# A change to a kernel

A Trainium2 kernel in Tile for eight cores. Each change is traced through the code before it is run; then its result is given, and at the end why.

## The inputs

From the reference program:

~~~python
kernel_name = 'mk_recurrent_d1_jaxref_r4_57a778'
~~~

The reference program's inputs, by name, type and shape, before any split over the cores:

~~~text
L0_attn_x: bfloat16 [16, 512, 256]
L0_attn_ln0_w: bfloat16 [256]
L0_attn_ln0_b: bfloat16 [256]
L0_attn_ln1_w: bfloat16 [256]
L0_attn_ln1_b: bfloat16 [256]
L0_attn_ln2_w: bfloat16 [256]
L0_attn_ln2_b: bfloat16 [256]
L0_attn_time_decay: bfloat16 [256]
L0_attn_time_first: bfloat16 [256]
L0_attn_tmk: bfloat16 [256]
L0_attn_tmv: bfloat16 [256]
L0_attn_tmr: bfloat16 [256]
L0_attn_Wk: bfloat16 [256, 256]
L0_attn_Wv: bfloat16 [256, 256]
L0_attn_Wr: bfloat16 [256, 256]
L0_attn_Wo: bfloat16 [256, 256]
L0_attn_cmk: bfloat16 [256]
L0_attn_cmr: bfloat16 [256]
L0_attn_Wfk: bfloat16 [1024, 256]
L0_attn_Wfr: bfloat16 [256, 256]
L0_attn_Wfv: bfloat16 [256, 1024]
L0_ffn_Wg: bfloat16 [256, 8]
L0_ffn_W1: bfloat16 [8, 256, 512]
L0_ffn_W2: bfloat16 [8, 512, 256]
~~~

## The kernel

This version passes the check below.

~~~python
import concourse.bass as bass
import concourse.tile as tile
from concourse import mybir
from concourse.masks import make_identity
from concourse.kernels.custom_comms.mesh import tile_mesh_allgather_device, tile_mesh_alltoall_device
F32 = mybir.dt.float32
BF = mybir.dt.bfloat16
I32 = mybir.dt.int32
A = mybir.AluOpType
ACT = mybir.ActivationFunctionType
AX = mybir.AxisListType
ET = mybir.EngineType
GROUPS = [list(range(8))]
EPS = 1e-5
CAP = 256
VA = ["ln1_w", "ln1_b", "tmk", "tmv", "tmr", "time_decay", "time_first"]
VB = ["ln2_w", "ln2_b", "cmk", "cmr"]
def input_shard_spec():
    return {"L0_attn_x": (("core_a", "core_b", "hbm"), None, None)}
def kernel(tc: tile.TileContext, ins: dict, outs: list) -> None:
    nc = tc.nc
    T, S = nc.tensor, nc.scalar
    V, G = nc.vector, nc.gpsimd
    out = outs[0]
    x_d = ins["L0_attn_x"][:].flatten_outer_dims()
    zbuf = nc.dram_tensor("zslots", [8 * CAP, 256], BF)
    ybuf = nc.dram_tensor("yslots", [8 * CAP, 256], BF)
    with tc.tile_pool(name="cst", bufs=1) as cst, tc.tile_pool(name="big", bufs=1) as big, \
            tc.tile_pool(name="wk", bufs=2) as wk, tc.tile_pool(name="sm", bufs=1) as sm, \
            tc.tile_pool(name="ps", bufs=2, space=bass.MemoryType.PSUM) as ps, \
            tc.tile_pool(name="pm", bufs=5, space=bass.MemoryType.PSUM) as pm, \
            tc.tile_pool(name="pq", bufs=1, space=bass.MemoryType.PSUM) as pq:
        S.preload_act_table_set("natural_log_exp_and_others")
        x_sb = big.tile([128, 8, 256], BF, name="x_sb")
        xv = x_d.rearrange("(i p) c -> p i c", p=128)
        nc.sync.dma_start(out=x_sb[:, 0:4, :], in_=xv[:, 0:4, :])
        nc.sync.dma_start(out=x_sb[:, 4:8, :], in_=xv[:, 4:8, :])
        ident = cst.tile([128, 128], BF, name="ident")
        make_identity(nc, ident[:])
        wg = cst.tile([128, 2, 8], BF, name="wg")
        vrA = cst.tile([14, 128], BF, name="vrA")
        vrB = cst.tile([8, 128], BF, name="vrB")
        for i, n in enumerate(VA[:4]):
            nc.scalar.dma_start(out=vrA[2 * i:2 * i + 2, :], in_=ins["L0_attn_" + n][:].rearrange("(h p) -> h p", p=128))
        nc.sync.dma_start(out=wg[:], in_=ins["L0_ffn_Wg"][:].rearrange("(h p) e -> p h e", p=128))
        l0 = cst.tile([128, 512], BF, name="l0")
        for i, n in enumerate(VA[4:]):
            nc.sync.dma_start(out=vrA[8 + 2 * i:10 + 2 * i, :], in_=ins["L0_attn_" + n][:].rearrange("(h p) -> h p", p=128))
        nc.sync.dma_start(out=l0[:, 0:256], in_=ins["L0_attn_ln0_w"][:].rearrange("(o c) -> o c", o=1).broadcast_to([128, 256]))
        nc.sync.dma_start(out=l0[:, 256:512], in_=ins["L0_attn_ln0_b"][:].rearrange("(o c) -> o c", o=1).broadcast_to([128, 256]))
        nat = {}
        for n in ["Wk", "Wv", "Wr", "Wo", "Wfr"]:
            nat[n] = cst.tile([128, 2, 256], BF, name="nat" + n)
            nc.sync.dma_start(out=nat[n][:], in_=ins["L0_attn_" + n][:].rearrange("(h p) c -> p h c", p=128))
        natfk = big.tile([128, 8, 256], BF, name="zs")
        nc.sync.dma_start(out=natfk[:], in_=ins["L0_attn_Wfk"][:].rearrange("(h p) c -> p h c", p=128))
        natfv = big.tile([128, 2, 1024], BF, name="ys")
        nc.sync.dma_start(out=natfv[:], in_=ins["L0_attn_Wfv"][:].rearrange("(h p) c -> p h c", p=128))
        zero = cst.tile([128, 256], BF, name="zero")
        V.memset(zero[:], 0.0)
        nc.sync.dma_start(out=zbuf[:].rearrange("(p i) c -> p i c", p=128), in_=zero[:].unsqueeze(1).broadcast_to([128, 8 * CAP // 128, 256]))
        w1 = cst.tile([128, 16, 512], BF, name="w1")
        w2 = cst.tile([128, 32, 256], BF, name="w2")
        ones_bf = cst.tile([128, 128], BF, name="ones_bf")
        V.memset(ones_bf[:], 1.0)
        c40 = cst.tile([128, 1], F32, name="c40")
        V.memset(c40[:], 40.0)
        mhalf = cst.tile([128, 8], F32, name="mhalf")
        V.memset(mhalf[:], -0.5)
        exps = cst.tile([128, 8], F32, name="exps")
        for j in range(8):
            V.memset(exps[:, j:j + 1], 2.0 ** (-28 + 4 * j) if j < 7 else 4.0)
        steps = cst.tile([128, 10], F32, name="steps")
        for r_ in range(10):
            V.memset(steps[:, r_:r_ + 1], 8.0 ** -r_)
        idf = cst.tile([128, 128], F32, name="idf")
        make_identity(nc, idf[:])
        iot = cst.tile([128, 8], F32, name="iot")
        G.iota(iot[:], [[1, 8]], base=0, channel_multiplier=0, allow_small_or_imprecise_dtypes=True)
        gm = cst.tile([128, 8], F32, name="gm")
        G.memset(gm[:], 1.0)
        G.affine_select(gm[:], gm[:], [[-16, 8]], A.is_ge, 0.0, base=0, channel_multiplier=1)
        G.affine_select(gm[:], gm[:], [[16, 8]], A.is_ge, 0.0, base=15, channel_multiplier=-1)
        for i, n in enumerate(VB):
            G.dma_start(out=vrB[2 * i:2 * i + 2, :], in_=ins["L0_attn_" + n][:].rearrange("(h p) -> h p", p=128))
        srep = big.tile([128, 8, 8, 16], F32, name="kf1")
        G.tensor_copy(srep[:], idf[:].rearrange("p (j s) -> p s j", s=8).unsqueeze(2).broadcast_to([128, 8, 8, 16]))
        hT = big.tile([128, 2, 2, 514], BF, name="hTa")
        G.memset(hT[:, :, :, 0:2], 0.0)
        h2T = big.tile([128, 2, 2, 514], BF, name="hTb")
        G.memset(h2T[:, :, :, 0:2], 0.0)
        utri = cst.tile([128, 128], BF, name="utri")
        G.memset(utri[:], 1.0)
        G.affine_select(utri[:], utri[:], [[1, 128]], A.is_gt, 0.0, base=0, channel_multiplier=-1)
        hotp = cst.tile([128, 8, 18], BF, name="hotp")
        G.memset(hotp[:], 0.0)
        hot = hotp[:, :, 9:17]
        y = big.tile([128, 8, 256], BF, name="y")
        pps, aas, bbs = [], [], []
        for k in range(2):
            pps.append(cst.tile([128, 513], F32, name="pp%d" % k))
            aas.append(cst.tile([128, 514], BF, name="aa%d" % k))
            bbs.append(cst.tile([128, 514], BF, name="bb%d" % k))
            G.memset(pps[k][:, 0:1], -1e38)
            G.memset(aas[k][:, 0:1], 0.0)
            G.memset(bbs[k][:, 0:1], 0.0)
        def stats(src, lo_, n, mean, var):
            st = sm.tile([128, n, 6], F32, name="st%d" % n)
            for i in range(n):
                V.bn_stats(st[:, i, :], src[:, lo_ + i, :])
                if i % 2:
                    yield
            me, mo = st[:, :, 1], st[:, :, 4]
            t = sm.tile([128, n], F32, name="st_t%d" % n)
            V.tensor_tensor(t[:], me, mo, A.subtract)
            V.tensor_tensor(var, st[:, :, 2], st[:, :, 5], A.add)
            V.tensor_tensor(mean, me, mo, A.add)
            V.tensor_tensor(t[:], t[:], t[:], A.mult)
            V.tensor_scalar(var, var, 1.0 / 256.0, EPS, A.mult, A.add)
            V.tensor_scalar(mean, mean, 0.5, None, A.mult)
            V.scalar_tensor_tensor(var, t[:], 0.25, var, A.mult, A.add)
        def rsq(dst, var):
            S.activation(dst, var, ACT.Ln)
            S.activation(dst, dst, ACT.Exp, scale=-0.5)
        def rsq_pool(dst, var):
            G.tensor_tensor(dst, var, mhalf[:, 0:4], A.pow)
        def run(g):
            for _ in g:
                pass
        def wTp(src):
            pt = ps.tile([128, 2, 256], BF, name="tp")
            for ch in range(2):
                for oh in range(2):
                    T.transpose(pt[:, ch, oh * 128:(oh + 1) * 128], src[:, oh, ch * 128:(ch + 1) * 128], ident[:])
            return pt
        def wT(n, mixer):
            pt = wTp(nat[n])
            res = cst.tile([128, 2, 2, 256], BF, name="T" + n)
            for ch in range(2):
                S.mul(res[:, 0, ch, :], pt[:, ch, :], col[mixer][ch])
                S.mul(res[:, 1, ch, :], pt[:, ch, :], ocol[mixer][ch])
            return res
        with tc.manual_schedule(engines={ET.PE, ET.Activation, ET.DVE, ET.Pool}):
            mean = cst.tile([128, 8], F32, name="mean")
            var = cst.tile([128, 8], F32, name="var")
            xT = big.tile([128, 2, 1024], BF, name="xT")
            for ch in range(2):
                pt = ps.tile([128, 1024], BF, name="tp")
                for i in range(8):
                    T.transpose(pt[:, i * 128:(i + 1) * 128], x_sb[:, i, ch * 128:(ch + 1) * 128], ident[:])
                S.copy(xT[:, ch, :], pt[:])
            run(stats(x_sb, 0, 8, mean[:], var[:]))
            r = cst.tile([128, 8], F32, name="r")
            rsq(r[:], var[:])
            plg = pm.tile([128, 9, 8], F32, name="mm")
            for ch in range(2):
                T.matmul(plg[:, 8, :], ones_bf[:], wg[:, ch, :], start=ch == 0, stop=ch == 1)
            for i in range(8):
                for ch in range(2):
                    T.matmul(plg[:, i, :], xT[:, ch, i * 128:(i + 1) * 128], wg[:, ch, :], start=ch == 0, stop=ch == 1)
            cs = sm.tile([128, 8], F32, name="cs")
            V.tensor_copy(cs[:], plg[:, 8, :])
            lg = sm.tile([128, 8, 8], F32, name="lg")
            B3 = [128, 8, 8]
            V.tensor_tensor(lg[:], mean[:].unsqueeze(2).broadcast_to(B3), cs[:].unsqueeze(1).broadcast_to(B3), A.mult)
            v2 = sm.tile([128, 8], F32, name="v2")
            V.tensor_scalar(v2[:], var[:], -EPS, None, A.add)
            V.tensor_tensor(lg[:], plg[:, 0:8, :], lg[:], A.subtract)
            V.tensor_tensor(lg[:], lg[:], r[:].unsqueeze(2).broadcast_to(B3), A.mult)
            V.tensor_tensor(v2[:], v2[:], r[:], A.mult)
            mx = sm.tile([128, 8], F32, name="mx")
            V.reduce_max(mx[:], lg[:], AX.X)
            V.tensor_tensor(v2[:], v2[:], r[:], A.mult)
            V.tensor_tensor(lg[:], lg[:], mx[:].unsqueeze(2).broadcast_to(B3), A.subtract)
            S.activation(lg[:], lg[:], ACT.Exp)
            V.tensor_scalar(v2[:], v2[:], EPS, None, A.add)
            r0 = cst.tile([128, 8], F32, name="r0")
            rsq(r0[:], v2[:])
            nmr = sm.tile([128, 8], F32, name="nmr")
            V.scalar_tensor_tensor(nmr[:], mean[:], -1.0, r[:], A.mult, A.mult)
            se = sm.tile([128, 8], F32, name="se")
            V.reduce_sum(se[:], lg[:], AX.X)
            V.reciprocal(se[:], se[:])
            pe = cst.tile([128, 8, 8], F32, name="pe")
            V.tensor_tensor(pe[:].rearrange("p e i -> p i e"), lg[:], se[:].unsqueeze(2).broadcast_to(B3), A.mult)
            V.tensor_tensor(r0[:], r0[:], r[:], A.mult)
            vals = cst.tile([128, 8, 8], F32, name="vals")
            tile_mesh_alltoall_device(tc, vals[:], pe[:], replica_groups=GROUPS)
            vc = cst.tile([128, 22], F32, name="vc")
            pv = pq.tile([128, 14], BF, name="sr")
            T.transpose(pv[:], vrA[:], ident[0:14, 0:14])
            V.tensor_copy(vc[:, 0:14], pv[:])
            col = {n: [vc[:, 2 * i + h:2 * i + h + 1] for h in range(2)] for i, n in enumerate(VA + VB)}
            om = cst.tile([128, 22], F32, name="om")
            V.tensor_scalar(om[:, 0:14], vc[:, 0:14], -1.0, 1.0, A.mult, A.add)
            ocol = {n: [om[:, 2 * i + h:2 * i + h + 1] for h in range(2)] for i, n in enumerate(VA + VB)}
            dec = cst.tile([128, 4], F32, name="dec")
            wcol = [dec[:, 2 + h:3 + h] for h in range(2)]
            ucol = col["time_first"]
            def consts2():
                ebase = cst.tile([128, 8], F32, name="ebase")
                V.tensor_scalar(ebase[:], iot[:], float(CAP), None, A.mult)
                iod = cst.tile([128, 8], F32, name="iod")
                V.tensor_scalar(iod[:], iot[:], -1.0, 8.0, A.mult, A.add)
                gidx = cst.tile([128, 1], F32, name="gidx")
                t8 = sm.tile([128, 8], F32, name="t8")
                V.tensor_scalar(t8[:], iot[:], 1.0, None, A.add)
                t8b = sm.tile([128, 8], F32, name="t8b")
                V.tensor_tensor(t8b[:], exps[:], gm[:], A.mult)
                V.tensor_tensor(t8[:], t8[:], gm[:], A.mult)
                thr0 = cst.tile([128, 1], F32, name="thr0")
                V.reduce_sum(thr0[:], t8b[:], AX.X)
                V.reduce_sum(gidx[:], t8[:], AX.X)
                return ebase, iod, gidx, thr0
            z = big.tile([128, 8, 256], BF, name="z")
            x0 = big.tile([128, 8, 256], BF, name="x0")
            def ln_T(src, b, wn, bn, dst, rsqf):
                m = sm.tile([128, 4], F32, name="m1")
                v = sm.tile([128, 4], F32, name="v1")
                yield from stats(src, 4 * b, 4, m[:], v[:])
                rr = sm.tile([128, 4], F32, name="r1")
                rsqf(rr[:], v[:])
                yield
                h = wk.tile([128, 4, 256], BF, name="hn")
                pt = ps.tile([128, 2, 512], BF, name="tp")
                for i in range(4):
                    V.tensor_scalar(h[:, i, :], src[:, 4 * b + i, :], m[:, i:i + 1], rr[:, i:i + 1], A.subtract, A.mult)
                    if i == 1:
                        yield
                for ch in range(2):
                    for i in range(4):
                        T.transpose(pt[:, ch, i * 128:(i + 1) * 128], h[:, i, ch * 128:(ch + 1) * 128], ident[:])
                    S.activation(dst[:, ch, b, 2:514], pt[:, ch, :], ACT.Identity, bias=col[bn][ch], scale=col[wn][ch])
                yield
            def ln1(b):
                zz = wk.tile([128, 4, 256], BF, name="hn")
                for i in range(4):
                    V.tensor_scalar(zz[:, i, :], x_sb[:, 4 * b + i, :], mean[:, 4 * b + i:4 * b + i + 1], r0[:, 4 * b + i:4 * b + i + 1], A.subtract, A.mult)
                    if i % 2:
                        yield
                V.tensor_tensor(zz[:], zz[:], l0[:, 0:256].unsqueeze(1).broadcast_to([128, 4, 256]), A.mult)
                yield
                V.tensor_tensor(x0[:, 4 * b:4 * b + 4, :], zz[:], l0[:, 256:512].unsqueeze(1).broadcast_to([128, 4, 256]), A.add)
                yield
                yield from ln_T(x0, b, "ln1_w", "ln1_b", hT, rsq)
            rw = big.tile([128, 2, 1024], BF, name="rw")
            x1 = x0
            xk2 = big.tile([128, 2, 2, 512], BF, name="xk2")
            kfs = [big.tile([128, 8, 512], BF, name="kf%d" % b) for b in range(2)]
            GR = [{} for _ in range(4)]
            def proj(W, b, oh):
                pk = pm.tile([128, 512], F32, name="mm")
                n = 0
                for which in range(2):
                    for ch in range(2):
                        T.matmul(pk[:], W[:, which, ch, oh * 128:(oh + 1) * 128], hT[:, ch, b, 2 - which:514 - which], start=n == 0, stop=n == 3)
                        n += 1
                return pk
            def P1(g):
                b, oh = g // 2, g % 2
                d = GR[g]
                pk, pvv, pr = proj(WkT, b, oh), proj(WvT, b, oh), proj(WrT, b, oh)
                pp = pps[g % 2]
                V.tensor_tensor_scan(pp[:, 1:513], wcol[oh].broadcast_to([128, 512]), pk[:], -1e38, A.add, A.max)
                vsb = wk.tile([128, 512], BF, name="vsb")
                S.copy(vsb[:], pvv[:])
                rc = wk.tile([128, 512], F32, name="rc")
                S.activation(rc[:], pr[:], ACT.Relu, bias=c40[:])
                er = wk.tile([128, 512], BF, name="er")
                S.activation(er[:], rc[:], ACT.Exp, scale=-1.0, bias=c40[:])
                G.tensor_scalar(er[:], er[:], 1.0, 1.0, A.add, A.mult)
                yield
                H = wk.tile([128, 512], BF, name="H")
                V.tensor_tensor(H[:], pk[:], pp[:, 0:512], A.subtract)
                yield
                mxx = wk.tile([128, 2, 512], BF, name="mxx")
                mnn = wk.tile([128, 2, 512], BF, name="mnn")
                V.tensor_scalar(mnn[:, 0, :], H[:], wcol[oh], 0.0, A.subtract, A.min)
                V.tensor_scalar(mnn[:, 1, :], H[:], ucol[oh], 0.0, A.add, A.min)
                ea = wk.tile([128, 2, 512], BF, name="ea")
                eb = wk.tile([128, 2, 512], BF, name="eb")
                S.activation(eb[:], mnn[:], ACT.Exp)
                yield
                V.tensor_scalar(mxx[:, 0, :], H[:], wcol[oh], 0.0, A.subtract, A.max)
                V.tensor_scalar(mxx[:, 1, :], H[:], ucol[oh], 0.0, A.add, A.max)
                S.activation(ea[:], mxx[:], ACT.Exp, scale=-1.0)
                Bv = wk.tile([128, 2, 512], BF, name="Bv")
                G.tensor_tensor(Bv[:, 0, :], eb[:, 0, :], vsb[:], A.mult)
                G.tensor_tensor(Bv[:, 1, :], eb[:, 1, :], vsb[:], A.mult)
                d.update(ea=ea, eb=eb, Bv=Bv, er=er)
                yield
            def P2(g):
                d = GR[g]
                ea, eb, Bv, er = d["ea"], d["eb"], d["Bv"], d["er"]
                aa, bb = aas[g % 2], bbs[g % 2]
                V.tensor_tensor_scan(bb[:, 1:513], ea[:, 0, :], eb[:, 0, :], 0.0, A.mult, A.add)
                yield
                den = wk.tile([128, 512], BF, name="den")
                V.tensor_tensor(den[:], bb[:, 0:512], ea[:, 1, :], A.mult)
                V.tensor_tensor(den[:], den[:], eb[:, 1, :], A.add)
                yield
                V.tensor_tensor(den[:], den[:], er[:], A.mult)
                ld = wk.tile([128, 512], F32, name="rc")
                S.activation(ld[:], den[:], ACT.Ln)
                S.activation(den[:], ld[:], ACT.Exp, scale=-1.0)
                V.tensor_tensor_scan(aa[:, 1:513], ea[:, 0, :], Bv[:, 0, :], 0.0, A.mult, A.add)
                yield
                num = wk.tile([128, 512], BF, name="num")
                V.tensor_tensor(num[:], aa[:, 0:512], ea[:, 1, :], A.mult)
                G.tensor_tensor(num[:], num[:], Bv[:, 1, :], A.add)
                d.update(num=num, den=den)
                yield
            def P3(g):
                b, oh = g // 2, g % 2
                d = GR[g]
                V.tensor_tensor(rw[:, oh, b * 512:(b + 1) * 512], d["num"][:], d["den"][:], A.mult)
            def post(b, rsqf):
                for i2 in range(2):
                    po = pm.tile([128, 2, 256], F32, name="mm")
                    ti = 4 * b + 2 * i2
                    for i in range(2):
                        for ch in range(2):
                            T.matmul(po[:, i, :], rw[:, ch, (ti + i) * 128:(ti + i + 1) * 128], WoT[:, ch, :], start=ch == 0, stop=ch == 1)
                    V.tensor_tensor(x1[:, ti:ti + 2, :], x0[:, ti:ti + 2, :], po[:], A.add)
                yield
                yield from ln_T(x1, b, "ln2_w", "ln2_b", h2T, rsqf)
            def mix2(b):
                for ch in range(2):
                    t1 = wk.tile([128, 512], BF, name="H")
                    V.tensor_scalar(t1[:], h2T[:, ch, b, 2:514], col["cmk"][ch], None, A.mult)
                    t2 = wk.tile([128, 512], BF, name="vsb")
                    V.tensor_scalar(t2[:], h2T[:, ch, b, 1:513], ocol["cmk"][ch], None, A.mult)
                    V.tensor_tensor(xk2[:, ch, b, :], t1[:], t2[:], A.add)
                    yield
            def cm1(b, sq):
                kf = kfs[b]
                for hb in range(8):
                    pk = pm.tile([128, 512], F32, name="mm")
                    for ch in range(2):
                        T.matmul(pk[:], WfkT[:, ch, hb * 128:(hb + 1) * 128], xk2[:, ch, b, :], start=ch == 0, stop=ch == 1)
                    S.activation(kf[:, hb, :], pk[:], ACT.Relu)
                    sq[hb % len(sq)].tensor_tensor(kf[:, hb, :], kf[:, hb, :], kf[:, hb, :], A.mult)
                    yield
            s_sb = big.tile([128, 8, 256], BF, name="s_sb")
            def cm2(b):
                kf = kfs[b]
                for i2 in range(2):
                    ti = 4 * b + 2 * i2
                    prk = pm.tile([128, 2, 256], F32, name="mm")
                    for i in range(2):
                        n = 0
                        for which in range(2):
                            for ch in range(2):
                                o_ = 2 - which + (2 * i2 + i) * 128
                                T.matmul(prk[:, i, :], h2T[:, ch, b, o_:o_ + 128], WfrT[:, which, ch, :], start=n == 0, stop=n == 3)
                                n += 1
                    thf = wk.tile([128, 2, 256], BF, name="num")
                    S.activation(thf[:], prk[:], ACT.Tanh, scale=0.5)
                    pkv = pm.tile([128, 2, 256], F32, name="mm")
                    for i in range(2):
                        for hb in range(8):
                            T.matmul(pkv[:, i, :], kf[:, hb, (2 * i2 + i) * 128:(2 * i2 + i + 1) * 128], WfvT[:, hb, :], start=hb == 0, stop=hb == 7)
                    t = wk.tile([128, 2, 256], BF, name="t")
                    V.scalar_tensor_tensor(t[:], thf[:], 1.0, pkv[:], A.add, A.mult)
                    V.tensor_tensor(t[:], t[:], x1[:, ti:ti + 2, :], A.add)
                    for i in range(2):
                        V.tensor_scalar(s_sb[:, ti + i, :], t[:, i, :], hg[:, ti + i:ti + i + 1], None, A.mult)
                    yield
            zs = big.tile([128, 16, 256], BF, name="zs")
            zsT = big.tile([128, 2, 2048], BF, name="zsT")
            ys = big.tile([128, 16, 256], BF, name="ys")
            def zT_(k):
                pt = ps.tile([128, 2, 512], BF, name="tp")
                for ch in range(2):
                    for i in range(4):
                        T.transpose(pt[:, ch, i * 128:(i + 1) * 128], zs[:, 4 * k + i, ch * 128:(ch + 1) * 128], ident[:])
                S.copy(zsT[:, :, k * 512:k * 512 + 512], pt[:])
            def moe1(e):
                gl = wk.tile([128, 4, 256], BF, name="gl")
                for fp in range(2):
                    ph = pm.tile([128, 2, 256], F32, name="mm")
                    for f in range(2):
                        for ch in range(2):
                            ff = 2 * fp + f
                            T.matmul(ph[:, f, :], w1[:, 2 * e + ch, ff * 128:(ff + 1) * 128], zsT[:, ch, e * 256:(e + 1) * 256], start=ch == 0, stop=ch == 1)
                    S.activation(gl[:, 2 * fp:2 * fp + 2, :], ph[:], ACT.Gelu)
                return gl
            def moe2(e, gl, eng):
                po = pm.tile([128, 2, 256], F32, name="mm")
                for st_ in range(2):
                    for f in range(4):
                        T.matmul(po[:, st_, :], gl[:, f, st_ * 128:(st_ + 1) * 128], w2[:, 4 * e + f, :], start=f == 0, stop=f == 3)
                if eng is S:
                    S.copy(ys[:, 2 * e:2 * e + 2, :], po[:])
                else:
                    V.tensor_copy(ys[:, 2 * e:2 * e + 2, :], po[:])
            def moe(lo_, hi):
                gl = None
                for e in range(lo_, hi):
                    if e % 2 == 0:
                        zT_(e // 2)
                    g_ = moe1(e)
                    if gl is not None:
                        moe2(e - 1, gl, S)
                        yield
                    gl = g_
                moe2(hi - 1, gl, S)
                nc.sync.dma_start(out=ybuf[256 * lo_:256 * hi, :].rearrange("(i p) c -> p i c", p=128), in_=ys[:, 2 * lo_:2 * hi, :])
                yield
            def seq(*gs):
                for g_ in gs:
                    yield from g_
            def fill_gen():
                nonlocal WkT, WvT, WrT
                S.activation(dec[:, 0:2], vc[:, 10:12], ACT.Exp)
                V.tensor_scalar(dec[:, 2:4], dec[:, 0:2], -1.0, None, A.mult)
                WkT = wT("Wk", "tmk")
                yield from ln1(0)
                WvT = wT("Wv", "tmv")
                WrT = wT("Wr", "tmr")
                yield from ln1(1)
                for i in range(8):
                    S.activation(z[:, i, :], x_sb[:, i, :], ACT.Identity, bias=nmr[:, i:i + 1], scale=r[:, i:i + 1])
                yield from P1(0)
                yield from P1(1)
            WkT = WvT = WrT = None
            ebase, iod, gidx, thr0 = consts2()
            fl = fill_gen()
            def fill(n=1):
                for _ in range(n):
                    next(fl, None)
            fill(3)
            pr_ = pq.tile([128, 8, 64], F32, name="sr")
            for s_ in range(8):
                rep_ = T.matmul(pr_[:, s_, :], srep[:, s_].rearrange("p g j -> p (g j)"), vals[:].rearrange("p r i -> p (r i)"), start=True, stop=True)
            for w_, src in ((w1, ins["L0_ffn_W1"][:].rearrange("e (h p) f -> p (e h) f", p=128)), (w2, ins["L0_ffn_W2"][:].rearrange("e (h p) d -> p (e h) d", p=128))):
                k_ = w_.shape[1] // 2
                for q in range(2):
                    d_ = nc.sync.dma_start(out=w_[:, q * k_:(q + 1) * k_, :], in_=src[:, q * k_:(q + 1) * k_, :])
                    tc.add_manual_dep(d_.ins, rep_.ins.name, mybir.DependencyInfo(mybir.DependencyClass.Sync, mybir.DependencyReason.DATA), reason="the exchange goes ahead of the expert weights")
            vr = cst.tile([128, 512], F32, name="vr")
            S.copy(vr[:], pr_[:].rearrange("p s f -> p (s f)"))
            junk = sm.tile([128, 512], BF, name="junk")
            def count(thr, mid=None):
                c = sm.tile([128, 1], F32, name="cnt")
                V.tensor_scalar(junk[:], vr[:], thr, 0.0, A.is_ge, A.add, accum_out=c[:])
                pc = pq.tile([128, 8], F32, name="sr")
                T.matmul(pc[:], c[:].broadcast_to([128, 128]), gm[:], start=True, stop=True)
                if mid is not None:
                    mid()
                fill()
                g = sm.tile([128, 7], F32, name="ge")
                n = sm.tile([128, 1], F32, name="ngt")
                V.tensor_scalar(g[:], pc[:, 0:7], 1024.0, 0.0, A.is_ge, A.add, accum_out=n[:])
                return g, n
            g, n = count(thr0[:])
            lo = cst.tile([128, 1], F32, name="lo")
            scl = cst.tile([128, 1], F32, name="scl")
            t7 = sm.tile([128, 7], F32, name="t7")
            V.tensor_tensor(t7[:], g[:], exps[:, 0:7], A.mult)
            V.reduce_max(lo[:], t7[:], AX.X)
            V.tensor_scalar(scl[:], lo[:], 2.0 ** -28, 2.0, A.max, A.mult)
            stp = cst.tile([128, 10], F32, name="stp")
            V.tensor_scalar(stp[:], steps[:], scl[:], None, A.mult)
            gst = cst.tile([128, 10], F32, name="gst")
            V.tensor_scalar(gst[:], stp[:], gidx[:], None, A.mult)
            thr = cst.tile([128, 1], F32, name="thr")
            V.tensor_tensor(thr[:], lo[:], gst[:, 0:1], A.add)
            nb = cst.tile([128, 1], F32, name="nb")
            for rnd in range(9):
                def mid(rnd=rnd):
                    if rnd < 8:
                        V.tensor_tensor(nb[:], lo[:], gst[:, rnd + 1:rnd + 2], A.add)
                g, n = count(thr[:], mid)
                if rnd < 8:
                    V.scalar_tensor_tensor(thr[:], n[:], stp[:, rnd:rnd + 1], nb[:], A.mult, A.add)
                V.scalar_tensor_tensor(lo[:], n[:], stp[:, rnd:rnd + 1], lo[:], A.mult, A.add)
            thrs = cst.tile([128, 8, 1], F32, name="thrs")
            tile_mesh_allgather_device(tc, thrs[:], lo[:], "R p f -> S p R f", replica_groups=GROUPS)
            fill(4)
            sel = sm.tile(B3, F32, name="sel")
            V.tensor_tensor(sel[:], pe[:], thrs[:].rearrange("p e f -> p (e f)").unsqueeze(2).broadcast_to(B3), A.is_ge)
            key = sm.tile(B3, F32, name="key")
            V.tensor_tensor(key[:], pe[:], sel[:], A.mult)
            V.scalar_tensor_tensor(key[:], sel[:], -1.0, key[:], A.add, A.add)
            kmx = sm.tile([128, 8], F32, name="kmx")
            V.reduce_max(kmx[:], key[:].rearrange("p e i -> p i e"), AX.X)
            V.tensor_scalar(kmx[:], kmx[:], 0.0, -2.0, A.is_ge, A.mult)
            q3 = sm.tile(B3, F32, name="q3")
            V.tensor_tensor(q3[:], pe[:], kmx[:].unsqueeze(1).broadcast_to(B3), A.add)
            V.tensor_tensor(key[:], key[:], q3[:], A.max)
            gw = cst.tile([128, 8], F32, name="gw")
            V.reduce_max(gw[:], key[:].rearrange("p e i -> p i e"), AX.X)
            V.tensor_tensor(sel[:], key[:], gw[:].unsqueeze(1).broadcast_to(B3), A.is_equal)
            V.tensor_tensor(sel[:], sel[:], iod[:].unsqueeze(2).broadcast_to(B3), A.mult)
            smx = sm.tile([128, 8], F32, name="smx")
            V.reduce_max(smx[:], sel[:].rearrange("p e i -> p i e"), AX.X)
            V.tensor_tensor(hot, sel[:], smx[:].unsqueeze(1).broadcast_to(B3), A.is_equal)
            prk_ = pq.tile([128, 8, 9], F32, name="sr")
            T.matmul(prk_[:], utri[:], hotp[:, :, 9:18], start=True, stop=False)
            for d in range(1, 9):
                T.matmul(prk_[:], ones_bf[:], hotp[:, :, 9 - d:18 - d], start=False, stop=d == 8)
            hg = cst.tile([128, 8], F32, name="hg")
            V.tensor_scalar(hg[:], gw[:], 0.5, None, A.mult)
            fill(2)
            rk = sm.tile([128, 8, 9], F32, name="rk")
            V.tensor_copy(rk[:], prk_[:])
            ov = sm.tile(B3, F32, name="ov")
            V.tensor_scalar(ov[:], rk[:, :, 0:8], float(CAP), 8192.0, A.is_ge, A.mult)
            V.tensor_tensor(ov[:], ov[:], rk[:, :, 0:8], A.add)
            V.tensor_tensor(ov[:], ov[:], ebase[:].unsqueeze(2).broadcast_to(B3), A.add)
            V.tensor_tensor(ov[:], ov[:], hot, A.mult)
            slf = sm.tile([128, 8], F32, name="slf")
            V.reduce_sum(slf[:], ov[:].rearrange("p e i -> p i e"), AX.X)
            slot = cst.tile([128, 8], I32, name="slot")
            V.tensor_copy(slot[:], slf[:])
            mxf = sm.tile([128, 1], F32, name="mxf")
            V.reduce_max(mxf[:], rk[:, :, 8], AX.X)
            mxi = cst.tile([128, 1], I32, name="mxi")
            V.tensor_copy(mxi[:], mxf[:])
            last = G.to_reg(8 * CAP - 1)
            spc = sm.tile([128, 8], F32, name="spc")
            def scatter(lo_, hi):
                for i in range(lo_, hi):
                    G.memset(spc[:, i:i + 1], 0.0)
                    d_ = G.indirect_dma_start(zbuf[:], bass.IndirectOffsetOnAxis(slot[:, i:i + 1], 0), z[:, i, :], None, bounds_check=last, oob_is_err=False)
                    if i:
                        tc.declare_no_dep(d_.ins, group="scatter", reason="slots are distinct")
                    tc.add_to_no_dep_group("scatter", d_.ins)
            run(fl)
            scatter(0, 4)
            run(P2(0))
            scatter(4, 8)
            for q in range(2):
                nc.sync.dma_start(out=zs[:, 8 * q:8 * q + 8, :], in_=zbuf[1024 * q:1024 * (q + 1), :].rearrange("(i p) c -> p i c", p=128))
            pv = pq.tile([128, 8], BF, name="sr")
            T.transpose(pv[:], vrB[:], ident[0:8, 0:8])
            V.tensor_copy(vc[:, 14:22], pv[:])
            V.tensor_scalar(om[:, 14:22], vc[:, 14:22], -1.0, 1.0, A.mult, A.add)
            WoT = cst.tile([128, 2, 256], BF, name="TWo")
            S.copy(WoT[:], wTp(nat["Wo"])[:])
            run(P2(1))
            P3(0)
            P3(1)
            WfrT = wT("Wfr", "cmr")
            WfkT = cst.tile([128, 2, 1024], BF, name="TWfk")
            WfvT = cst.tile([128, 8, 256], BF, name="TWfv")
            for ch in range(2):
                pt = ps.tile([128, 1024], BF, name="tp")
                for hb in range(8):
                    T.transpose(pt[:, hb * 128:(hb + 1) * 128], natfk[:, hb, ch * 128:(ch + 1) * 128], ident[:])
                S.copy(WfkT[:, ch, :], pt[:])
            run(post(0, rsq))
            for k in range(2):
                pt = ps.tile([128, 4, 256], BF, name="tp")
                for hb in range(4):
                    for ch in range(2):
                        T.transpose(pt[:, hb, ch * 128:(ch + 1) * 128], natfv[:, ch, (4 * k + hb) * 128:(4 * k + hb + 1) * 128], ident[:])
                S.mul(WfvT[:, 4 * k:4 * k + 4, :], pt[:], 0.5)
            m_ = moe(0, 4)
            p_ = seq(P1(2), mix2(0), P1(3))
            next(m_)
            next(p_)
            run(m_)
            run(p_)
            run(cm1(0, [G]))
            run(P2(2))
            P3(2)
            run(P2(3))
            P3(3)
            run(post(1, rsq_pool))
            run(mix2(1))
            run(moe(4, 8))
            run(cm1(1, [V]))
            G.memset(y[:], 0.0)
            for i in range(8):
                G.indirect_dma_start(y[:, i, :], None, ybuf[:], bass.IndirectOffsetOnAxis(slot[:, i:i + 1], 0), bounds_check=last, oob_is_err=False)
            run(cm2(0))
            run(cm2(1))
            cnt_r = nc.values_load(mxi[0:1, 0:1], engines=[ET.PE, ET.Activation, ET.DVE], min_val=0, max_val=1024)
            with tc.If(cnt_r > CAP):
                zT = big.tile([128, 2, 1024], BF, name="xT")
                for ch in range(2):
                    pt = ps.tile([128, 1024], BF, name="tp")
                    for i in range(8):
                        T.transpose(pt[:, i * 128:(i + 1) * 128], z[:, i, ch * 128:(ch + 1) * 128], ident[:])
                    S.copy(zT[:, ch, :], pt[:])
                hf32 = sm.tile(B3, F32, name="hf32")
                V.tensor_copy(hf32[:], hot)
                V.memset(y[:], 0.0)
                for e in range(8):
                    for hf in range(2):
                        glf = big.tile([128, 4, 512], BF, name="rw")
                        for ff in range(4):
                            ph = pm.tile([128, 512], F32, name="mm")
                            for ch in range(2):
                                T.matmul(ph[:], w1[:, 2 * e + ch, ff * 128:(ff + 1) * 128], zT[:, ch, hf * 512:(hf + 1) * 512], start=ch == 0, stop=ch == 1)
                            S.activation(glf[:, ff, :], ph[:], ACT.Gelu)
                        for i in range(4):
                            po = pm.tile([128, 256], F32, name="mm")
                            for f in range(4):
                                T.matmul(po[:], glf[:, f, i * 128:(i + 1) * 128], w2[:, 4 * e + f, :], start=f == 0, stop=f == 3)
                            ti = hf * 4 + i
                            V.scalar_tensor_tensor(y[:, ti, :], po[:], hf32[:, e, ti:ti + 1], y[:, ti, :], A.mult, A.add)
            of = out[:].flatten_outer_dims().rearrange("(r i p) c -> p r i c", r=8, p=128)
            for q in range(4):
                ti = 2 * q
                tg = wk.tile([128, 2, 256], BF, name="den")
                for i in range(2):
                    S.activation(tg[:, i, :], y[:, ti + i, :], ACT.Tanh, scale=hg[:, ti + i:ti + i + 1])
                V.scalar_tensor_tensor(tg[:], tg[:], 1.0, y[:, ti:ti + 2, :], A.add, A.mult)
                V.tensor_tensor(tg[:], tg[:], s_sb[:, ti:ti + 2, :], A.mult)
                mine = wk.tile([128, 2, 256], BF, name="mine")
                V.tensor_tensor(mine[:], tg[:], x_sb[:, ti:ti + 2, :], A.add)
                every = big.tile([128, 8, 512], BF, name=["zs", "zsT", "kf0", "ys"][q])
                tile_mesh_allgather_device(tc, every[:], mine[:].rearrange("p i c -> p (i c)"), "R p f -> S p R f", replica_groups=GROUPS)
                for i in range(2):
                    (nc.sync if i else nc.scalar).dma_start(out=of[:, :, ti + i, :], in_=every[:, :, i * 256:(i + 1) * 256])
~~~

## The check

Each version is built for the chip and then run in the instruction-level simulator with its race detector on. The run must end, and the outputs must be finite and agree with the reference within bounds. A version can fail by a data race, a semaphore race, a deadlock, NaN or inf, wrong values, a read of memory that it has not written, or a refusal by the build. The simulator fills memory that was never written with NaN and refuses most reads of bytes that still belong to an earlier tile. Tile gives a tile its slot at its first write; tiles of one tag take their slots in the order in which the code first writes them, while other ready work may be reordered; a deadlock over slots is found when the kernel is built.

## Change 1, to the kernel above

~~~diff
--- before.py
+++ after.py
@@ -49,16 +49,19 @@
         nc.sync.dma_start(out=l0[:, 0:256], in_=ins["L0_attn_ln0_w"][:].rearrange("(o c) -> o c", o=1).broadcast_to([128, 256]))
         nc.sync.dma_start(out=l0[:, 256:512], in_=ins["L0_attn_ln0_b"][:].rearrange("(o c) -> o c", o=1).broadcast_to([128, 256]))
         nat = {}
+        late = []
         for n in ["Wk", "Wv", "Wr", "Wo", "Wfr"]:
             nat[n] = cst.tile([128, 2, 256], BF, name="nat" + n)
-            nc.sync.dma_start(out=nat[n][:], in_=ins["L0_attn_" + n][:].rearrange("(h p) c -> p h c", p=128))
+            d_ = nc.sync.dma_start(out=nat[n][:], in_=ins["L0_attn_" + n][:].rearrange("(h p) c -> p h c", p=128))
+            if n in ("Wo", "Wfr"):
+                late.append(d_)
         natfk = big.tile([128, 8, 256], BF, name="zs")
-        nc.sync.dma_start(out=natfk[:], in_=ins["L0_attn_Wfk"][:].rearrange("(h p) c -> p h c", p=128))
+        late.append(nc.sync.dma_start(out=natfk[:], in_=ins["L0_attn_Wfk"][:].rearrange("(h p) c -> p h c", p=128)))
         natfv = big.tile([128, 2, 1024], BF, name="ys")
-        nc.sync.dma_start(out=natfv[:], in_=ins["L0_attn_Wfv"][:].rearrange("(h p) c -> p h c", p=128))
+        late.append(nc.sync.dma_start(out=natfv[:], in_=ins["L0_attn_Wfv"][:].rearrange("(h p) c -> p h c", p=128)))
         zero = cst.tile([128, 256], BF, name="zero")
         V.memset(zero[:], 0.0)
-        nc.sync.dma_start(out=zbuf[:].rearrange("(p i) c -> p i c", p=128), in_=zero[:].unsqueeze(1).broadcast_to([128, 8 * CAP // 128, 256]))
+        late.append(nc.sync.dma_start(out=zbuf[:].rearrange("(p i) c -> p i c", p=128), in_=zero[:].unsqueeze(1).broadcast_to([128, 8 * CAP // 128, 256])))
         w1 = cst.tile([128, 16, 512], BF, name="w1")
         w2 = cst.tile([128, 32, 256], BF, name="w2")
         ones_bf = cst.tile([128, 128], BF, name="ones_bf")
@@ -256,19 +259,16 @@
                         T.matmul(pk[:], W[:, which, ch, oh * 128:(oh + 1) * 128], hT[:, ch, b, 2 - which:514 - which], start=n == 0, stop=n == 3)
                         n += 1
                 return pk
-            def P1(g):
+            def P1a(g):
                 b, oh = g // 2, g % 2
-                d = GR[g]
-                pk, pvv, pr = proj(WkT, b, oh), proj(WvT, b, oh), proj(WrT, b, oh)
+                pk = proj(WkT, b, oh)
                 pp = pps[g % 2]
                 V.tensor_tensor_scan(pp[:, 1:513], wcol[oh].broadcast_to([128, 512]), pk[:], -1e38, A.add, A.max)
+                pvv, pr = proj(WvT, b, oh), proj(WrT, b, oh)
                 vsb = wk.tile([128, 512], BF, name="vsb")
                 S.copy(vsb[:], pvv[:])
                 rc = wk.tile([128, 512], F32, name="rc")
                 S.activation(rc[:], pr[:], ACT.Relu, bias=c40[:])
-                er = wk.tile([128, 512], BF, name="er")
-                S.activation(er[:], rc[:], ACT.Exp, scale=-1.0, bias=c40[:])
-                G.tensor_scalar(er[:], er[:], 1.0, 1.0, A.add, A.mult)
                 yield
                 H = wk.tile([128, 512], BF, name="H")
                 V.tensor_tensor(H[:], pk[:], pp[:, 0:512], A.subtract)
@@ -277,17 +277,26 @@
                 mnn = wk.tile([128, 2, 512], BF, name="mnn")
                 V.tensor_scalar(mnn[:, 0, :], H[:], wcol[oh], 0.0, A.subtract, A.min)
                 V.tensor_scalar(mnn[:, 1, :], H[:], ucol[oh], 0.0, A.add, A.min)
-                ea = wk.tile([128, 2, 512], BF, name="ea")
-                eb = wk.tile([128, 2, 512], BF, name="eb")
-                S.activation(eb[:], mnn[:], ACT.Exp)
+                GR[g].update(vsb=vsb, rc=rc, mxx=mxx, mnn=mnn)
                 yield
                 V.tensor_scalar(mxx[:, 0, :], H[:], wcol[oh], 0.0, A.subtract, A.max)
                 V.tensor_scalar(mxx[:, 1, :], H[:], ucol[oh], 0.0, A.add, A.max)
-                S.activation(ea[:], mxx[:], ACT.Exp, scale=-1.0)
+            def P1b(g):
+                d = GR[g]
+                eb = wk.tile([128, 2, 512], BF, name="eb")
+                S.activation(eb[:], d["mnn"][:], ACT.Exp)
+                ea = wk.tile([128, 2, 512], BF, name="ea")
+                S.activation(ea[:], d["mxx"][:], ACT.Exp, scale=-1.0)
+                er = wk.tile([128, 512], BF, name="er")
+                S.activation(er[:], d["rc"][:], ACT.Exp, scale=-1.0, bias=c40[:])
                 Bv = wk.tile([128, 2, 512], BF, name="Bv")
-                G.tensor_tensor(Bv[:, 0, :], eb[:, 0, :], vsb[:], A.mult)
-                G.tensor_tensor(Bv[:, 1, :], eb[:, 1, :], vsb[:], A.mult)
+                G.tensor_tensor(Bv[:, 0, :], eb[:, 0, :], d["vsb"][:], A.mult)
+                G.tensor_scalar(er[:], er[:], 1.0, 1.0, A.add, A.mult)
+                G.tensor_tensor(Bv[:, 1, :], eb[:, 1, :], d["vsb"][:], A.mult)
                 d.update(ea=ea, eb=eb, Bv=Bv, er=er)
+            def P1(g):
+                yield from P1a(g)
+                P1b(g)
                 yield
             def P2(g):
                 d = GR[g]
@@ -338,8 +347,12 @@
                     pk = pm.tile([128, 512], F32, name="mm")
                     for ch in range(2):
                         T.matmul(pk[:], WfkT[:, ch, hb * 128:(hb + 1) * 128], xk2[:, ch, b, :], start=ch == 0, stop=ch == 1)
-                    S.activation(kf[:, hb, :], pk[:], ACT.Relu)
-                    sq[hb % len(sq)].tensor_tensor(kf[:, hb, :], kf[:, hb, :], kf[:, hb, :], A.mult)
+                    how = sq[hb % len(sq)]
+                    if how == "v":
+                        V.scalar_tensor_tensor(kf[:, hb, :], pk[:], 0.0, pk[:], A.max, A.mult)
+                    else:
+                        S.activation(kf[:, hb, :], pk[:], ACT.Relu)
+                        {"sg": G, "sv": V}[how].tensor_tensor(kf[:, hb, :], kf[:, hb, :], kf[:, hb, :], A.mult)
                     yield
             s_sb = big.tile([128, 8, 256], BF, name="s_sb")
             def cm2(b):
@@ -369,12 +382,15 @@
             zs = big.tile([128, 16, 256], BF, name="zs")
             zsT = big.tile([128, 2, 2048], BF, name="zsT")
             ys = big.tile([128, 16, 256], BF, name="ys")
-            def zT_(k):
+            def zT_(k, eng):
                 pt = ps.tile([128, 2, 512], BF, name="tp")
                 for ch in range(2):
                     for i in range(4):
                         T.transpose(pt[:, ch, i * 128:(i + 1) * 128], zs[:, 4 * k + i, ch * 128:(ch + 1) * 128], ident[:])
-                S.copy(zsT[:, :, k * 512:k * 512 + 512], pt[:])
+                if eng is S:
+                    S.copy(zsT[:, :, k * 512:k * 512 + 512], pt[:])
+                else:
+                    V.tensor_copy(zsT[:, :, k * 512:k * 512 + 512], pt[:])
             def moe1(e):
                 gl = wk.tile([128, 4, 256], BF, name="gl")
                 for fp in range(2):
@@ -394,17 +410,17 @@
                     S.copy(ys[:, 2 * e:2 * e + 2, :], po[:])
                 else:
                     V.tensor_copy(ys[:, 2 * e:2 * e + 2, :], po[:])
-            def moe(lo_, hi):
+            def moe(lo_, hi, ez, ey):
                 gl = None
                 for e in range(lo_, hi):
                     if e % 2 == 0:
-                        zT_(e // 2)
+                        zT_(e // 2, ez)
                     g_ = moe1(e)
                     if gl is not None:
-                        moe2(e - 1, gl, S)
+                        moe2(e - 1, gl, ey)
                         yield
                     gl = g_
-                moe2(hi - 1, gl, S)
+                moe2(hi - 1, gl, ey)
                 nc.sync.dma_start(out=ybuf[256 * lo_:256 * hi, :].rearrange("(i p) c -> p i c", p=128), in_=ys[:, 2 * lo_:2 * hi, :])
                 yield
             def seq(*gs):
@@ -418,11 +434,18 @@
                 yield from ln1(0)
                 WvT = wT("Wv", "tmv")
                 WrT = wT("Wr", "tmr")
-                yield from ln1(1)
+                yield from P1(0)
                 for i in range(8):
                     S.activation(z[:, i, :], x_sb[:, i, :], ACT.Identity, bias=nmr[:, i:i + 1], scale=r[:, i:i + 1])
-                yield from P1(0)
                 yield from P1(1)
+            def weave(*gs):
+                gs = list(gs)
+                while gs:
+                    for g_ in list(gs):
+                        try:
+                            next(g_)
+                        except StopIteration:
+                            gs.remove(g_)
             WkT = WvT = WrT = None
             ebase, iod, gidx, thr0 = consts2()
             fl = fill_gen()
@@ -436,8 +459,9 @@
             for w_, src in ((w1, ins["L0_ffn_W1"][:].rearrange("e (h p) f -> p (e h) f", p=128)), (w2, ins["L0_ffn_W2"][:].rearrange("e (h p) d -> p (e h) d", p=128))):
                 k_ = w_.shape[1] // 2
                 for q in range(2):
-                    d_ = nc.sync.dma_start(out=w_[:, q * k_:(q + 1) * k_, :], in_=src[:, q * k_:(q + 1) * k_, :])
-                    tc.add_manual_dep(d_.ins, rep_.ins.name, mybir.DependencyInfo(mybir.DependencyClass.Sync, mybir.DependencyReason.DATA), reason="the exchange goes ahead of the expert weights")
+                    late.append(nc.sync.dma_start(out=w_[:, q * k_:(q + 1) * k_, :], in_=src[:, q * k_:(q + 1) * k_, :]))
+            for d_ in late:
+                tc.add_manual_dep(d_.ins, rep_.ins.name, mybir.DependencyInfo(mybir.DependencyClass.Sync, mybir.DependencyReason.DATA), reason="the exchange goes ahead of these loads")
             vr = cst.tile([128, 512], F32, name="vr")
             S.copy(vr[:], pr_[:].rearrange("p s f -> p (s f)"))
             junk = sm.tile([128, 512], BF, name="junk")
@@ -528,11 +552,14 @@
                         tc.declare_no_dep(d_.ins, group="scatter", reason="slots are distinct")
                     tc.add_to_no_dep_group("scatter", d_.ins)
             run(fl)
+            l1 = ln1(1)
             scatter(0, 4)
             run(P2(0))
+            next(l1), next(l1), next(l1)
             scatter(4, 8)
             for q in range(2):
                 nc.sync.dma_start(out=zs[:, 8 * q:8 * q + 8, :], in_=zbuf[1024 * q:1024 * (q + 1), :].rearrange("(i p) c -> p i c", p=128))
+            P3(0)
             pv = pq.tile([128, 8], BF, name="sr")
             T.transpose(pv[:], vrB[:], ident[0:8, 0:8])
             V.tensor_copy(vc[:, 14:22], pv[:])
@@ -540,8 +567,6 @@
             WoT = cst.tile([128, 2, 256], BF, name="TWo")
             S.copy(WoT[:], wTp(nat["Wo"])[:])
             run(P2(1))
-            P3(0)
-            P3(1)
             WfrT = wT("Wfr", "cmr")
             WfkT = cst.tile([128, 2, 1024], BF, name="TWfk")
             WfvT = cst.tile([128, 8, 256], BF, name="TWfv")
@@ -550,28 +575,23 @@
                 for hb in range(8):
                     T.transpose(pt[:, hb * 128:(hb + 1) * 128], natfk[:, hb, ch * 128:(ch + 1) * 128], ident[:])
                 S.copy(WfkT[:, ch, :], pt[:])
-            run(post(0, rsq))
+            run(l1)
+            P3(1)
             for k in range(2):
                 pt = ps.tile([128, 4, 256], BF, name="tp")
                 for hb in range(4):
                     for ch in range(2):
                         T.transpose(pt[:, hb, ch * 128:(ch + 1) * 128], natfv[:, ch, (4 * k + hb) * 128:(4 * k + hb + 1) * 128], ident[:])
                 S.mul(WfvT[:, 4 * k:4 * k + 4, :], pt[:], 0.5)
-            m_ = moe(0, 4)
-            p_ = seq(P1(2), mix2(0), P1(3))
-            next(m_)
-            next(p_)
-            run(m_)
-            run(p_)
-            run(cm1(0, [G]))
-            run(P2(2))
+            weave(seq(P1a(2), P1a(3)), moe(0, 4, S, S), seq(post(0, rsq_pool), mix2(0)))
+            S.preload_act_table_set("natural_log_exp_and_others")
+            P1b(2)
+            P1b(3)
+            weave(cm1(0, ["sg", "v"]), P2(2))
+            weave(P2(3))
             P3(2)
-            run(P2(3))
             P3(3)
-            run(post(1, rsq_pool))
-            run(mix2(1))
-            run(moe(4, 8))
-            run(cm1(1, [V]))
+            weave(moe(4, 8, V, V), seq(post(1, rsq_pool), mix2(1), cm1(1, ["v", "sv"])))
             G.memset(y[:], 0.0)
             for i in range(8):
                 G.indirect_dma_start(y[:, i, :], None, ybuf[:], bass.IndirectOffsetOnAxis(slot[:, i:i + 1], 0), bounds_check=last, oob_is_err=False)
@@ -615,4 +635,4 @@
                 every = big.tile([128, 8, 512], BF, name=["zs", "zsT", "kf0", "ys"][q])
                 tile_mesh_allgather_device(tc, every[:], mine[:].rearrange("p i c -> p (i c)"), "R p f -> S p R f", replica_groups=GROUPS)
                 for i in range(2):
-                    (nc.sync if i else nc.scalar).dma_start(out=of[:, :, ti + i, :], in_=every[:, :, i * 256:(i + 1) * 256])
+                    nc.sync.dma_start(out=of[:, :, ti + i, :], in_=every[:, :, i * 256:(i + 1) * 256])
~~~

### Trace

**1. The hunks in order.**
- `late` collects the loads of `natWo`, `natWfr`, `natfk` (big tag `zs`) and `natfv` (tag `ys`), and the zero fill of `zbuf`.
- `P1` is split into `P1a` (projections, H, mnn, mxx) and `P1b` (exponentials, Bv, er). Tags are `mm` with 5 PSUM slots, and `vsb`, `rc`, `H`, `mxx`, `mnn`, `ea`, `eb`, `er`, `Bv` with 2 each.
- `cm1` gains a form `"v"` that squares straight from `pk`.
- `zT_` and `moe` take engine arguments.
- `fill_gen` drops `ln1(1)`, and `weave` is new.
- Every `late` DMA depends on `rep_`.
- `l1 = ln1(1)` moves beside the scatter, and `P3(0)`/`P3(1)` move.
- Two weaves replace the later serial runs, and a second `preload_act_table_set` is added.
- All output DMAs issue from sync.

**2. Late loads.** Could a `late` DMA be needed before `rep_`? PE work before `rep_` transposes x, `vrA`, `nat["Wk"]` and the first ln1 output. `natWo`, `natWfr`, `natfk` and `natfv` are first read after `scatter(4, 8)`. `zbuf` is next touched by the scatter. `rep_` needs `vals` and `srep`, and neither comes from these loads. So the dataflow has no cycle.

On SP order, the manual list is `engines={ET.PE, ET.Activation, ET.DVE, ET.Pool}`, without SP, so ready sync DMAs may pass the late ones. The inside of `tile_mesh_alltoall_device` is not printed.

**3. Fill order.** Is everything produced before use with `ln1(1)` gone? `ln1(0)` gives 4 yields and its `ln_T` gives 5. Each `P1` gives 4, making 17 in all. The calls are 3 + 10 + 4 + 2 = 19, so `fl` ends before `run(fl)`. `z` is written on the resume after `P1(0)`, ahead of `scatter`. `P1(0)` and `P1(1)` have b=0 and read only `hT[:, ch, 0, ...]`, written by `ln_T(x0, 0, ...)`.

`l1` gets three steps (two halves of `zz`, then the mult), and `run(l1)` writes x0 and hT for b=1. `P1a(2)` comes after that line. `m1`, `v1`, `r1` and `st4` have one slot each, but no two `ln_T` generators are ever interleaved. This order holds.

**4. First weave, by rounds.**
- Round 1: `P1a(2)` projections; moe experts 0 and 1 plus `moe2(0)`; both `post` tiles.
- Round 2: H(2); `moe1(2)`, `moe2(1)`; bn_stats 0 and 1.
- Round 3: mnn(2); `moe1(3)`, `moe2(2)`; bn_stats 2 and 3.
- Round 4: mxx(2) and `P1a(3)` projections; `moe2(3)`; rest of the statistics and the Pool `pow`.
- Round 5: H(3); h tiles 0 and 1.
- Round 6: mnn(3); h tiles 2 and 3, transposes, h2T.
- Round 7: mxx(3); `mix2` ch 0.
- Round 8: `mix2` ch 1.

**5. PSUM slots in it.** `pk(2)` is held from round 1 until `V.tensor_tensor(H[:], pk[:], ...)` in round 2. The other four `mm` slots circulate. `pvv`, `pr`, `ph` and moe's `po` are released by Activation work of the same round, and post's `po` by the DVE add. No PE write waits on a DVE instruction that itself waits on later PE work.

**6. Tag `vsb`.** `vsb(2)` and `vsb(3)` fill both slots and are read only in `P1b`, after the weave. In round 7 `mix2` writes `t2`, also `name="vsb"`. Does DVE then wait for ever?

DVE stops at `t2` until Pool runs `G.tensor_tensor(Bv[:, 1, :], eb[:, 1, :], d["vsb"][:], ...)` of `P1b(2)`. That needs eb(2), an exp of mnn(2), written in round 3. Activation's last weave work is h2T in round 6, whose DVE inputs precede `t2`. Slots of `eb`, `ea`, `er` and `Bv` were freed by `P2(0)` and `P2(1)`. So Activation and Pool reach `P1b(2)` without DVE, and ch 0 proceeds.

The second `t2` waits at most for the release of `vsb(3)` in `P1b(3)`, whose mnn(3) and mxx(3) precede round 7's `t2`. `t1` uses `H`, whose readers for g=2 and g=3 are already past. DVE stalls, but there is no cycle.

**7. Other held tags.** `rc(2)` and `rc(3)` are released by `P1b`, ahead of `ld` in `P2(2)`. num/den for g=2 and g=3 occupy two slots until `P3(2)` and `P3(3)`, which precede the next use. `zs` is loaded only after the natfk transposes release that slot, and those need nothing from `zs`. `ys` is written in the weave after the natfv transposes. These close.

**8. Form `"v"` of `cm1`.** `V.scalar_tensor_tensor(kf[:, hb, :], pk[:], 0.0, pk[:], A.max, A.mult)`. Where do the operands live? `pk = pm.tile([128, 512], F32, name="mm")`, and `pm` is PSUM. The first tensor input is `pk[:]` and the second is `pk[:]` too; 0.0 is an immediate. Both tensor inputs are therefore PSUM.

The Trainium skill's PSUM page says that a VectorE instruction may take at most one tensor input from PSUM, and that the second is otherwise read as zeros with no error reported. Pointer scalars are exempt, but this input is a full [128, 512] tensor. The parent's `V.scalar_tensor_tensor(t[:], thf[:], 1.0, pkv[:], ...)` pairs an SBUF tile with a PSUM tile, so it does not cover this form.

**9. What follows from it.** Under that rule the product is max(pk, 0) × 0 = 0.
- `cm1(0, ["sg", "v"])`: hb 0 goes through Relu and the Pool square, hb 1 is zeroed, hb 4 is right, hb 7 is zeroed. The zeroed blocks are 1, 3, 5 and 7.
- `cm1(1, ["v", "sv"])`: blocks 0, 2, 4 and 6 are zeroed.

`cm2` sums `kf[:, hb, ...]` against `WfvT` over all 8 blocks, so `pkv` loses half its terms in every token. It feeds `s_sb`, then `tg`, then the output: finite and off. A simulator that multiplies the true values would give relu², the intended result. Whether the builder rejects the pair is not shown.

**10. Remaining places.** The second weave's DVE copies of `pt` and `po` have one PSUM input and SBUF outputs. `rsq_pool` uses SBUF tiles only. Its `mix2(1)` finds `vsb` free. `preload_act_table_set` in mid-kernel repeats a call already made at the start; its builder lines are not printed. The output DMAs on sync read `every` after its allgather, as tracked tiles.

**11. Weighing.** Ordering and slots come out sound, with the `vsb` stall in step 6 the tightest place. The fault on every schedule is the two-PSUM operand pair in `cm1`. By the stated rule it silently zeroes half of `kf`, so wrong values are forecast. A refusal by the build is the next possibility, and a pass remains if neither build nor simulator models the rule.

Verdict before the run: it gives wrong values (chance of passing: 42 in 100).

### Result

The version was refused by the build.

~~~text
AssertionError: scalar_tensor_tensor: in0 and in1 cannot both be in PSUM; an instruction reads at most one non-scalar input from PSUM (copy one to SBUF first)
~~~

## Trying a fix

Step 8 found this fault, and step 11 kept a build refusal open. The message's `in0` and `in1` are the two `pk[:]` inputs of the `"v"` line in `cm1`. A repair must read `pk` once and square an SBUF tile, still without Activation.

~~~diff
--- before.py
+++ after.py
@@ -350,5 +350,6 @@
                     how = sq[hb % len(sq)]
                     if how == "v":
-                        V.scalar_tensor_tensor(kf[:, hb, :], pk[:], 0.0, pk[:], A.max, A.mult)
+                        V.tensor_scalar(kf[:, hb, :], pk[:], 0.0, None, A.max)
+                        V.tensor_tensor(kf[:, hb, :], kf[:, hb, :], kf[:, hb, :], A.mult)
                     else:
                         S.activation(kf[:, hb, :], pk[:], ACT.Relu)
~~~

The first DVE instruction has `pk` as its only tensor input, and the second reads only `kf` in SBUF. The result is relu squared with the rounding of the `"sv"` form. No tile or slot is added, and `pk` is released after one read. The remaining risk is what the refusal hid: `late` edges from earlier loads to the later `rep_`, the second table preload, and the weave's `vsb` stall. A pass is more likely than not. Chance of passing: 75 in 100.

The patched version passed the check.

The run confirms that the check passes with the `"v"` form split in two, though not on a chip. The patch cures the fault and keeps that form off Activation; it gives up the fused instruction, and relu is now rounded to BF before squaring. "A repair must read `pk` once" is too strong: the rule is one PSUM input per instruction. No hunk was tested alone. No other printed place shows the slip.

## Why change 1 failed

The deciding rule is that a VectorE instruction takes at most one tensor input from PSUM. The Trainium skill's PSUM page gives it for the chip, and the builder enforces it by an assertion. That both views are the same tile makes no difference.

Before the change, `S.activation(kf[:, hb, :], pk[:], ACT.Relu)` did the only read of `pk`, and the square took both its inputs from the SBUF tile `kf`.

The first call to meet the assertion is likely `cm1(0, ["sg", "v"])` at `hb` 1, since `sq[hb % len(sq)]` gives "sg" at `hb` 0.

On a chip. The build refuses this version, so no program exists and nothing reaches a chip.

The trace in hindsight. Steps 8 and 9 found the line and the rule, then the forecast chose the wrong outcome: step 11 ranked wrong values above a refusal. The chip's silence about a second PSUM input says nothing of the build. The memory spaces of both operands are static in the printed code, and the check's list of failures includes a refusal by the build, so a rule on operand placement could be tested before any value existed. The verdict's 42 percent for a pass also sat badly with a rule broken on every schedule.

Step 3's 17 yields against 19 calls recount correctly. Step 6's `vsb` stall also stands in the patched version, which builds and runs. Two details are false without touching the cause. Step 2 has the first ln1 output transposed before `rep_`, but `fill(3)` stops after the multiply by `l0[:, 0:256]`, so those transposes come after it. Step 1 counts two weaves where the diff has four `weave` calls, so step 10's "second weave" is the last of them.

To carry over. When a change makes or alters a VectorE instruction that reads PSUM, check the pool of each tensor input. At most one may be in PSUM, and the same tile given twice counts as two. The build refused such a `scalar_tensor_tensor` here, so forecast a refusal ahead of wrong values.
